# A change to a kernel

A Trainium2 kernel in raw Bass. Each change is traced through the code before it is run; then its result is given, and at the end why.

## The inputs

From the reference program:

~~~python
kernel_name = 'mk_prb_d2_jaxref_r8_78e25d'
~~~

The reference program's inputs, by name, type and shape:

~~~text
L0_attn_x: float32 [8, 256, 256]
L0_attn_Wq: float32 [256, 256]
L0_attn_Wk: float32 [256, 256]
L0_attn_Wv: float32 [256, 256]
L0_attn_Wo: float32 [256, 256]
L0_ffn_gate_w: float32 [8, 256]
L0_ffn_shared_wg: float32 [352, 256]
L0_ffn_shared_wu: float32 [352, 256]
L0_ffn_shared_wd: float32 [256, 352]
L0_ffn_exp_wg: float32 [8, 176, 256]
L0_ffn_exp_wu: float32 [8, 176, 256]
L0_ffn_exp_wd: float32 [8, 256, 176]
L1_attn_W_d_q: float32 [85, 256]
L1_attn_b_d_q: float32 [85]
L1_attn_q_norm_g: float32 [85]
L1_attn_q_norm_b: float32 [85]
L1_attn_W_u_q: float32 [256, 85]
L1_attn_b_u_q: float32 [256]
L1_attn_W_d_kv: float32 [136, 256]
L1_attn_b_d_kv: float32 [136]
L1_attn_kv_norm_g: float32 [128]
L1_attn_kv_norm_b: float32 [128]
L1_attn_W_u_kv: float32 [384, 128]
L1_attn_b_u_kv: float32 [384]
L1_attn_W_o: float32 [256, 256]
L1_attn_b_o: float32 [256]
L1_ffn_gate_W_packed: int32 [2048, 128]
L1_ffn_gate_scales: float32 [2048, 8]
L1_ffn_up_W_packed: int32 [2048, 128]
L1_ffn_up_scales: float32 [2048, 8]
L1_ffn_down_W_packed: int32 [256, 1024]
L1_ffn_down_scales: float32 [256, 64]
~~~

## The kernel

This version passes the check below. Parts that the changes do not touch are left out, as marked.

~~~python
from contextlib import ExitStack
import concourse.bass as bass
from concourse import mybir
F32 = mybir.dt.float32
F32R = mybir.dt.float32r
BF16 = mybir.dt.bfloat16
F16 = mybir.dt.float16
I32 = mybir.dt.int32
U16 = mybir.dt.uint16
U32 = mybir.dt.uint32
ALU = mybir.AluOpType
ACT = mybir.ActivationFunctionType
AX = mybir.AxisListType
P = 128
D = 256
KD = D // P
BATCHES, SEQ = 8, 256
TOKENS = BATCHES * SEQ
NT = 512
G = TOKENS // NT
EPS = 1e-5
E_FF, N_EXP, SH_FF = 176, 8, 352
T0 = 3
ST_M = [128, 128, SH_FF - 256]
SU_W = SH_FF + N_EXP
HALVES, HG = 2, 2
TT = HG * NT // P
TILES = 23
PAIRS = (TILES + 1) // 2
ROWS = TILES * P
E_CH = E_FF // 2
E_COLS = 2 * 2 * E_FF + 2 * D
ROUTE_SCALE = 2.5
DENOM = float(D) ** 0.5 / SEQ
MLP = 2048
T1 = MLP // P
H, DH, DN, DR = 16, 16, 8, 8
D_Q, D_KV = D // 3, D // 2
C_W = D_Q + D_KV + DR
# ... lines 40 to 47 left out
COLS = 14
O_QKV = 3 * KD * D
# ... lines 50 to 53 left out
O_E = O_SD + T0 * D
W0_COLS = O_E + N_EXP * E_COLS
PIECES0 = [(0, 896), (896, O_SD), (O_SD, O_E)] + [(O_E + e * E_COLS, O_E + (e + 1) * E_COLS) for e in range(N_EXP)]
R_MASK = P
R_DESC = R_MASK + N_EXP * TT
R_START = R_DESC + N_EXP
R_COLS = R_START + 24
ROUTE_STEPS = 31
# ... lines 62 to 68 stand in the diff
A_O = A_UKV + 2 * D
WA_COLS = A_O + KD * D
NS = 4
STAGE = E_COLS
EARLY, TURN_W = 13, 15
# ... lines 74 to 86 stand in the diff
                       mask_c, route_c, q4, s4, x1s, w4s, xs0, xs1, ys0, ys1, out):
    ctx = ExitStack()
    with ctx:
        def sb(name, shape, dt, where=ctx):
            return where.enter_context(nc.sbuf_tensor(name, shape, dt))
        def sem(name):
            return ctx.enter_context(nc.semaphore(name))
# ... lines 94 to 103 left out
        epsb = sb("epsb", [P, 1], F32)
# ... lines 105 to 107 left out
        w_at = sb("w_at", [1, HALVES, 24], I32)
        yg = sb("yg", [P, 2, D], F32)
# ... lines 110 to 113 left out
        xc = sb("xc", [P, KD, NT], F32)
# ... lines 115 to 133 left out
        c0 = ExitStack()
        cl = ExitStack()
        late = sb("late", [P, 2 * O_QKV], F32, cl)
# ... lines 137 to 144 left out
        sign = sb("sign", [P, QW], U16, c0)
        code = sb("code", [P, 2, QW], U16, c0)
        scl = sb("scl", [P, 2, QW], F32, c0)
        scl_h = sb("scl_h", [P, 2, QW], BF16, c0)
        w4h = sb("w4h", [P, 2, QW], F32R, c0)
        w4l = sb("w4l", [P, 2, QW], F32R, c0)
        unit = sb("unit", [P, 1], F32, c0)
# ... lines 152 to 158 stand in the diff
        total = sb("total", [P, 2, TT], F32, c0)
        filled = sb("filled", [P, 3, N_EXP], F32, c0)
        place_f = sb("place_f", [P, 2, TT], F32, c0)
        xn = sb("xn", [P, 4, D], F32, c0)
        lgt1 = sb("lgt1", [P, NT], F32, c0)
# ... lines 164 to 173 left out
        bc = sb("bc", [P, C_W], F32, c1)
        bv = sb("bv", [P, D], F32, c1)
        gb = sb("gb", [P, COLS], F32, c1)
        bqc = sb("bqc", [P, 2, KD], F32, c1)
        bout = sb("bout", [P, KD], F32, c1)
        spreadf = sb("spreadf", [P, P], F32, c1)
        ident = sb("ident", [P, P], BF16, c1)
        maskq = sb("maskq", [P, P], BF16, c1)
        maskk = sb("maskk", [P, P], BF16, c1)
# ... lines 183 to 213 left out
        acc = ctx.enter_context(nc.psum_tensor("acc", [P, KD, NT], F32))
# ... lines 215 to 220 left out
        s_const = sem("constants_in")
        s_bc = sem("latent_biases_in")
# ... lines 223 to 235 left out
        s_lgt, s_lg, s_sig, s_rt, s_pfx = map(sem, ("logit_rows", "logits", "scores", "route_steps", "counts"))
        s_disp = [sem(f"rows_out{i}") for i in range(2)]
        s_xs = [sem(f"rows_in{i}") for i in range(2)]
        s_tx, s_xth, s_xtl = map(sem, ("rows_turned", "rows_hi", "rows_split"))
        s_egu, s_sil, s_eh, s_eth, s_hth, s_htl, s_ey, s_yo = map(
# ... lines 241 to 247 stand in the diff
        s_res = sem("residual")
# ... lines 249 to 251 left out
        s_bits, s_sclh, s_scll, s_code, s_w4 = map(
            sem, ("bit_steps", "scales_hi", "scales_split", "codes", "w4_parts"))
        s_w4out, s_w4in = [sem(f"w4_stored{i}") for i in range(2)], [sem(f"w4_in{i}") for i in range(len(W4_CUTS))]
# ... lines 255 to 293 left out
        def count_bank(h):
            return (pv, acc[:, 0, N_EXP * TT:])[h]
        def x_parts(g):
            return (xh, xl) if g % 2 == 0 else (xh1, xl1)
        def gate_bank(t):
# ... lines 299 to 310 stand in the diff
            return pair_of(q) if q % TILES % 2 or q % TILES == TILES - 1 else None
        def pair_of(q):
            return PAIRS * (q // TILES) + q % TILES // 2
        def pair_tiles(pp):
# ... lines 315 to 321 stand in the diff
            a = 2 * (pp % PAIRS)
# ... lines 323 to 329 left out
        half = O_QKV // 2
        pieces = [(w0[:, a:a + half], wqh[:, a:a + half], wql[:, a:a + half]) for a in (0, half)]
# ... lines 332 to 336 left out
        def staged(n):
# ... lines 338 to 357 stand in the diff
            def tokens_in(g):
                sp.dma_start(token_rows(g), xtok[:, 4 * g:4 * g + 4, :]).then_inc(s_tok[g], 16)
            def piece(n):
                if NS <= n < EARLY:
                    sp.wait_ge(s_wlo[n % 2], lo_of[n % 2].index(n - NS) + 1)
                sp.dma_start(staged(n), pieces[n][0]).then_inc(s_stage[n % NS], 16)
            def x_in(n):
                src = xT[:, :, n * NT:(n + 1) * NT] if n < G else x1_at(n - G)
                sp.dma_start(xg(n), src).then_inc(s_x[n % 2], 16)
            def x1_out(g):
                sp.wait_ge(s_res, g + 1)
                if g:
                    sp.wait_ge(s_out, 16 * g)
                sp.dma_start(x1_at(g), xg(g)).then_inc(s_out, 16)
# ... lines 372 to 379 left out
            def w4_out(k):
                sp.wait_ge(s_w4, 2 * (k + 1))
                for i, src in enumerate((w4h, w4l)):
                    sp.dma_start(w4_at(w4s[i], k // 2, k % 2), src[:, k % 2, :].bitcast(F32)).then_inc(s_w4out[k % 2], 16)
                if k % 2 and k // 2 + 2 < NQ:
# ... lines 385 to 391 stand in the diff
                h = pp // PAIRS
                if pp % PAIRS == 0:
                    sp.wait_ge(s_disp[h], 16 * 2 * TT)
# ... lines 395 to 399 left out
                sp.dma_start(rows_in[:, b:b + pair_tiles(pp), :], pair_rows(xs_d[h], pp)).then_inc(s_xs[pp % 2], 16)
            def rows_store(pp):
                sp.wait_ge(s_yo, pp + 1)
                b = 2 * (pp % 2)
                sp.dma_start(pair_rows(ys_d[pp // PAIRS], pp), rows_out[:, b:b + pair_tiles(pp), :]).then_inc(
                    s_yd[pp % 2], 16)
# ... lines 406 to 411 stand in the diff
            piece(1)
            tokens_in(1)
            piece(2)
            piece(3)
            x_in(0)
            piece(4)
            piece(5)
            tokens_in(2)
            tokens_in(3)
# ... lines 421 to 433 stand in the diff
                sp.wait_ge(s_wlo[i], len([n for n in lo_of[i] if n < EARLY]))
# ... lines 435 to 452 stand in the diff
            for q in range(HALVES * TILES):
# ... lines 454 to 456 left out
                if turned is not None and turned + 2 < HALVES * PAIRS:
# ... lines 458 to 492 stand in the diff
                    def q_slots(part):
# ... lines 494 to 512 left out
            for n in range(G, 2 * G + 1):
                if n > G:
# ... lines 515 to 517 left out
                    if n + 1 < 2 * G:
# ... lines 519 to 524 stand in the diff
            def prod(o, lo_hi_w, x_hi, x_lo, first, last):
# ... lines 526 to 529 left out
            def ln_mean(n):
                m = n - G
                pe.wait_ge(s_cadd, 4 * (m + 1))
                if n > G:
                    pe.wait_ge(s_vb, 2 * m)
                for k in range(KD):
                    mm = pe.matmul(ln_bank(n), ones[:, :], xg(n)[:, k, :], start=k == 0, stop=k == KD - 1)
                mm.then_inc(s_mean, 1)
# ... lines 538 to 544 left out
                pe.wait_ge(s_xh, n - G + 1)
# ... lines 546 to 552 stand in the diff
                    mm = pe.transpose(back_bank(c)[:, k * P:(k + 1) * P], back_rows(c)[:, 1, k * P:(k + 1) * P], identf[:, :])
                mm.then_inc(s_cbt, 1)
            def down(tile_no, col, rows, last, first=False):
                pe.wait_ge(s_hl, tile_no + 1)
                th, tl = h_parts(tile_no)
                for m in range(KD):
                    s = slice(col + m * P, col + (m + 1) * P)
                    mm = prod(acc[:, m, :], (wh[0:rows, s], wl[0:rows, s]), th[0:rows, :], tl[0:rows, :],
                              first, last)
                mm.then_inc(s_dn, 1)
# ... lines 563 to 572 left out
            def turn_logits(h):
                pe.wait_ge(s_lgt, HG * (h + 1))
                if h:
                    pe.wait_ge(s_res, G)
                for i in range(TT):
                    mm = pe.transpose(logit_bank(h)[:, i * N_EXP:(i + 1) * N_EXP],
                                      logit_part(i // 4)[:, i % 4 * P:(i % 4 + 1) * P],
                                      identf[ST_M[2]:ST_M[2] + N_EXP, ST_M[2]:ST_M[2] + N_EXP])
                mm.then_inc(s_lg, 1)
            def counts(h):
                pe.wait_ge(s_rt, ROUTE_STEPS * h + 12)
                if h == 0:
                    pe.wait_ge(s_const, 32)
                n = N_EXP * TT
                pe.matmul(count_bank(h)[:, 0:n], rc[:, 0:P], rt[:, 4, :], start=True, stop=True, skip_group_check=True)
                pe.matmul(count_bank(h)[:, n:2 * n], ones[:, :], rt[:, 4, :], start=True, stop=True,
                          skip_group_check=True).then_inc(s_pfx, 1)
            def qkv(g, m, j):
                which, bank, done = ((2, (0, 3), s_v), (1, (1, 0), s_k), (0, (2, 1), s_q))[j]
                if g and m == 0 and j != 1:
                    pe.wait_ge(s_h, T0 * g - (j == 0))
# ... lines 594 to 603 left out
                mm.then_inc(done, 1)
# ... lines 605 to 632 left out
            def turn_rows(pp):
# ... lines 634 to 636 left out
                else:
                    pe.wait_ge(s_h, T0 * G)
                for t in range(pair_tiles(pp)):
                    for k in range(KD):
                        mm = pe.transpose(ring[2][:, t * D + k * P:t * D + (k + 1) * P],
# ... lines 642 to 648 stand in the diff
                pe.wait_ge(s_xtl, pp + 1)
# ... lines 650 to 652 left out
                for k in range(KD):
                    tok = slice(t * D + k * P, t * D + (k + 1) * P)
                    xi, xo = hh[:, pp % 2, tok], hl[:, pp % 2, tok]
                    cols = bass.ds(at + (O_E + k * 2 * E_FF), 2 * E_FF)
# ... lines 657 to 670 left out
            def expert_out(q, at):
# ... lines 672 to 676 left out
                for c in range(2):
                    tok = slice(c * P, (c + 1) * P)
                    gi, go = hth[0:E_CH, q % 2, tok], htl[0:E_CH, q % 2, tok]
                    cols = bass.ds(at + (O_E + 4 * E_FF + c * D), D)
# ... lines 681 to 683 left out
                mm.then_inc(s_ey, 1)
# ... lines 685 to 688 left out
            qkv(0, 0, 0)
# ... lines 690 to 699 stand in the diff
                    pe.wait_ge(s_wlo[0], 2)
# ... lines 701 to 710 stand in the diff
                shared_down(g, 1)
                if g < G - 1:
                    qkv(g + 1, 0, 0)
                else:
                    for i in range(2):
                        pe.wait_ge(s_wlo[i], len([n for n in lo_of[i] if n < EARLY]))
                    turn_rows(0)
                shared_down(g, 2)
            at = [None] * HALVES * TILES
# ... lines 720 to 730 stand in the diff
                    turn_gated(q - 1)
                if q == 0:
# ... lines 733 to 743 stand in the diff
            turn_gated(HALVES * TILES - 1)
            for q in (HALVES * TILES - 2, HALVES * TILES - 1):
                expert_out(q, at[q])
# ... lines 747 to 887 left out
                mm.then_inc(s_ao, 1)
# ... lines 889 to 895 stand in the diff
            for g in range(G):
# ... lines 897 to 904 stand in the diff
                    half1(g, t, 0).then_inc(s_gate, 1)
                def up1(t):
                    n = T0 * G + g * T1 + t
                    pe.wait_ge(s_h, n)
                    half1(g, t, 1).then_inc(s_gu, 1)
# ... lines 910 to 918 stand in the diff
                gate1(0)
# ... lines 920 to 953 left out
                if g < G - 1:
                    back(4 * g + 7)
                    pe.wait_ge(s_cadd, 4 * g + 8)
# ... lines 957 to 1030 left out
        def _(a):
            def ln_square(n):
                a.wait_ge(s_xc, n - G + 1)
                a.activation(sq[:, :, :], xc[:, :, :], ACT.Square).then_inc(s_sq, 1)
# ... lines 1035 to 1037 left out
            def ln_hi(n):
                a.wait_ge(s_xn, n - G + 1)
                a.wait_ge(s_gu, T0 * G + T1 * (n - G))
                a.activation(xh[:, :, :], xc[:, :, :], ACT.Copy).then_inc(s_xh, 1)
            def weights(*which):
                for n in which:
                    a.wait_ge(s_stage[n % NS], 16 * (n // NS + 1))
                    if n == TURNED:
                        a.wait_ge(s_turnw, 3)
                    a.activation(pieces[n][1], staged(n), ACT.Copy).then_inc(s_whi, 1)
            def scales_hi(n):
                a.wait_ge(s_scl[n % 2], 16 * (n // 2 + 1))
                a.activation(scl_h[:, n % 2, :], scl[:, n % 2, :], ACT.Copy, scale=F4_UNIT).then_inc(s_sclh, 1)
# ... lines 1051 to 1055 left out
            def split_h(n, rows):
                a.wait_ge(s_h, n + 1)
                if n >= 3:
                    a.wait_ge(s_dn, h_before(n) + 1)
                if n < T0 * G and n % T0 == 1:
                    a.wait_ge(s_oproj, n // T0 + 1)
                a.activation(h_parts(n)[0][0:rows, :], hf[0:rows, n % 2, :], ACT.Copy).then_inc(s_hh, 1)
            def token_std(g):
                a.wait_ge(s_bx, 8 * (g + 1))
                a.activation(sdx[:, g, :], mvx[:, g, :, 1], ACT.Sqrt, bias=epsb[:, :]).then_inc(s_sdx, 1)
            def tokens_hi(g):
                for k in range(KD):
                    a.wait_ge(s_xt, KD * g + k + 1)
                    if g >= 2 and k == 0:
                        a.wait_ge(s_gu, T0 * (g - 1))
                    a.activation(x_parts(g)[0][:, k, :], acc[:, k, :], ACT.Copy).then_inc(s_xh0, 1)
            def logit_rows(g):
                rows = slice(ST_M[2], ST_M[2] + N_EXP)
                a.wait_ge(s_gu, T0 * (g + 1))
# ... lines 1075 to 1077 left out
            def scores_of(h):
                a.wait_ge(s_lg, h + 1)
                if h:
                    a.wait_ge(s_rt, ROUTE_STEPS * h)
                a.activation(rt[:, 0, :], logit_bank(h)[:, 0:N_EXP * TT], ACT.Sigmoid).then_inc(s_sig, 1)
# ... lines 1083 to 1099 left out
            def gated_hi(q):
# ... lines 1101 to 1103 left out
                if q >= 2:
                    a.wait_ge(s_ey, q - 1)
                a.activation(hth[0:E_CH, q % 2, :], turned_bank(q), ACT.Copy).then_inc(
                    s_hth, 1)
            def expert_rows(pp):
                n = pair_tiles(pp)
                a.wait_ge(s_ey, TILES * (pp // PAIRS) + 2 * (pp % PAIRS) + n)
                if pp >= 2:
                    a.wait_ge(s_yd[pp % 2], 16 * (pp // 2))
# ... lines 1113 to 1135 stand in the diff
                        logit_rows(g)
                    activate(n, ring[gate_bank(t)], ST_M[t], ACT.Silu)
                    if t:
                        split_h(n - 1, ST_M[t - 1])
                    if g < 2:
# ... lines 1141 to 1155 stand in the diff
                if turned_in(q) is not None:
                    rows_hi(turned_in(q))
                if q >= 1:
                    gated_hi(q - 1)
                if q == 0:
# ... lines 1161 to 1182 stand in the diff
                a.wait_ge(s_bn, 8 * (nb + 1))
                a.activation(cstd[:, :], mv[:, :, 1], ACT.Sqrt, bias=epsb[:, :]).then_inc(s_cstd, 1)
            def affine_latents(nb):
                if nb == 0:
                    a.wait_ge(s_const, 16 * 9)
                a.wait_ge(s_ctr, nb + 1)
                for w, rows in ((0, D_QR), (1, P)):
                    a.activation(ctf[0:rows, w, :], ring[2][0:rows, w * SEQ:(w + 1) * SEQ], ACT.Identity,
                                 scale=gb[0:rows, 2 * w:2 * w + 1], bias=gb[0:rows, 2 * w + 1:2 * w + 2]).then_inc(s_ct, 1)
# ... lines 1192 to 1194 left out
            def q_first(nb):
# ... lines 1196 to 1198 left out
                else:
                    for done in s_slot:
                        a.wait_ge(done, SLOTS * nb)
# ... lines 1202 to 1207 left out
            def k_first(nb):
                a.wait_ge(s_qkv, 3 * nb + 2)
                for m in range(KD):
                    a.activation(kp[:, 0, m, :], ring[2][:, m * SEQ:(m + 1) * SEQ], ACT.Identity,
                                 bias=gb[:, C_BK + m:C_BK + m + 1]).then_inc(s_k0, 1)
# ... lines 1213 to 1215 left out
            def activate1(n):
                a.wait_ge(s_gate, n - T0 * G + 1)
# ... lines 1218 to 1244 left out
            for g in range(G):
                b0, b1 = 2 * g, 2 * g + 1
                tile = lambda t: T0 * G + g * T1 + t
                gelu = lambda t: activate1(tile(t))
                hi = lambda t: split_h(tile(t), P)
                def probs_e(nb, *fills):
                    for f in fills:
                        exponentials(nb, f)
# ... lines 1253 to 1258 stand in the diff
                hi(0)
# ... lines 1260 to 1321 left out
        def _(pool):
            def low(dst, src, hi):
                return pool.tensor_tensor(dst, src, hi.bitcast(F32), ALU.subtract)
            def split_h(n, rows):
                pool.wait_ge(s_hh, n + 1)
                th, tl = h_parts(n)
                low(tl[0:rows, :], hf[0:rows, n % 2, :], th[0:rows, :]).then_inc(s_hl, 1)
            def weights(*which):
                for n in which:
                    pool.wait_ge(s_whi, n + 1)
                    low(pieces[n][2], staged(n), pieces[n][1]).then_inc(s_wlo[1], 1)
            def w4_parts(k):
                n = k // 2
                pool.wait_ge(s_code, k + 1)
                pool.wait_ge(s_scll, n + 1)
                if k >= 2:
                    pool.wait_ge(s_w4out[k % 2], 32 * n)
                w = code[:, k % 2, :].bitcast(F16)
                pool.tensor_tensor(w4h[:, k % 2, :], w, scl_h[:, n % 2, :], ALU.mult).then_inc(s_w4, 1)
                pool.tensor_tensor(w4l[:, k % 2, :], w, scl[:, n % 2, :], ALU.mult).then_inc(s_w4, 1)
            def rows_out_to(h, *tiles):
                pool.wait_ge(s_rt, ROUTE_STEPS * h + 28)
                pool.wait_ge(s_fill[h], 16)
                for i in tiles:
                    for a in range(2):
                        pool.indirect_dma_start(xs_d[h][:, :], bass.IndirectOffsetOnAxis(ap=slot[:, h, a, i:i + 1], axis=0),
                                                tokens(HG * h + i // 4, i % 4), None).then_inc(s_disp[h], 16)
            def rows_back(c):
                h, i = c // TT, c % TT
                if i == 0:
                    for done in s_yd:
                        pool.wait_ge(done, 16 * PAIRS // 2 * (h + 1))
                if c == 0:
                    for done in s_fill:
# ... lines 1356 to 1367 stand in the diff
            weights(5)
            split_h(1, ST_M[1])
            split_h(2, ST_M[2])
# ... lines 1371 to 1392 stand in the diff
            w4_parts(7)
# ... lines 1394 to 1409 stand in the diff
                pool.wait_ge(s_w4out[i], 32 * NQ)
# ... lines 1411 to 1469 left out
        def _(v):
# ... lines 1471 to 1479 left out
            def ln_inverse(n, *quarters):
                for i in quarters:
                    v.wait_ge(s_std, n - G + 1)
                    cols = slice(i * P, (i + 1) * P)
                    v.reciprocal(std_of(n)[:, cols], std_of(n)[:, cols]).then_inc(s_rstd, 1)
            def ln_scale(n):
                v.wait_ge(s_rstd, 4 * (n - G + 1))
                v.tensor_tensor(xc[:, :, :], xc[:, :, :], std_of(n)[:, :].unsqueeze(1).to_broadcast([P, KD, NT]),
                                ALU.mult).then_inc(s_xn, 1)
            def ln_lo(n):
                v.wait_ge(s_xh, n - G + 1)
                sub(xl[:, :, :], xc[:, :, :], xh[:, :, :]).then_inc(s_xl, 1)
            def weights(*which):
                for n in which:
                    v.wait_ge(s_whi, n + 1)
                    sub(pieces[n][2], staged(n), pieces[n][1]).then_inc(s_wlo[0], 1)
# ... lines 1496 to 1520 left out
            def choose(h, a):
# ... lines 1522 to 1543 left out
            def shares(h):
# ... lines 1545 to 1555 left out
            def offsets(h):
# ... lines 1557 to 1575 left out
            def positions(h):
# ... lines 1577 to 1591 left out
            def owners(h):
                r = ROUTE_STEPS * h
                past = rt[0:1, 4:7, :].rearrange("p a b -> p (a b)").rearrange("p (j e) -> p j e", e=N_EXP)
                v.tensor_tensor(past, rc[0:1, R_START:R_START + 24].unsqueeze(2).to_broadcast([1, 24, N_EXP]),
                                filled[0:1, 2:3, :].to_broadcast([1, 24, N_EXP]), ALU.is_ge).then_inc(s_rt, 1)
                v.wait_ge(s_rt, r + 29)
                v.tensor_reduce(rt[0:1, 3, 0:24], past, AX.X, ALU.add).then_inc(s_rt, 1)
                v.wait_ge(s_rt, r + 30)
                v.tensor_scalar(w_at[0:1, h, :], rt[0:1, 3, 0:24], float(N_EXP - 1), float(E_COLS), ALU.min,
                                ALU.mult).then_inc(s_rt, 1)
            def attention(g, m):
# ... lines 1603 to 1605 left out
                if g and m == 0:
                    v.wait_ge(s_hl, T0 * g)
                v.tensor_tensor(vfl[:, m, :], ring[(1, 0)[m]][:, :], vs[:, m, :], ALU.mult).then_inc(s_kv, 1)
                v.wait_ge(s_kv, n + 1)
                for b in range(NT // SEQ):
                    cols = slice(b * SEQ, (b + 1) * SEQ)
# ... lines 1612 to 1620 left out
            def residual(g):
                v.wait_ge(s_dn, T0 * (g + 1))
# ... lines 1623 to 1637 left out
                    s_htl, 1)
# ... lines 1639 to 1652 stand in the diff
                                ALU.add).then_inc(s_cadd, 1)
            def turn_weights():
# ... lines 1655 to 1658 left out
                v.tensor_tensor(own, own, part(1), ALU.mult).then_inc(s_turnw, 1)
# ... lines 1660 to 1666 stand in the diff
                    v.wait_ge(s_code, k)
# ... lines 1668 to 1672 left out
                if j == 0:
# ... lines 1674 to 1679 stand in the diff
                v.tensor_tensor(code[:, j, :], mag[:, :], sign[:, :], ALU.bitwise_or).then_inc(s_code, 1)
            def gated(n, bank, rows):
                v.wait_ge(s_act, n + 1)
                if n % T0 == 0:
                    v.wait_ge(s_vhl, 2 * (n // T0) + 2)
                if n >= 2:
                    v.wait_ge(s_hl, n - 1)
                v.tensor_tensor(hf[0:rows, n % 2, :], act[0:rows, n % 2, :], bank[0:rows, :],
# ... lines 1688 to 1693 stand in the diff
            tokens_lo(0)
            token_stats(1)
            token_norm(1)
            weights(2)
            v.wait_ge(s_prep, SETUP0)
            for g in range(G):
# ... lines 1700 to 1715 stand in the diff
                    gated(g * T0 + t, ring[gate_bank(t) + 1], ST_M[t])
# ... lines 1717 to 1719 left out
                    if g == 0 and t == 1:
                        weights(6)
# ... lines 1722 to 1724 left out
                    if g == 1 and t == 0:
                        weights(8)
                    if g == 1 and t == 1:
# ... lines 1728 to 1740 stand in the diff
                        codes(5)
# ... lines 1742 to 1745 left out
            for q in range(HALVES * TILES):
# ... lines 1747 to 1753 left out
                if q == 2:
                    choose(1, 1)
                if q == 3:
                    shares(1)
                if q == 5:
                    offsets(1)
                if q == 6:
# ... lines 1761 to 1786 stand in the diff
            def gated1(n):
# ... lines 1788 to 1790 left out
            def bias_latents(nb):
                v.wait_ge(s_cps, nb + 1)
                if nb == 0:
                    v.wait_ge(s_bc, 16)
# ... lines 1795 to 1820 left out
            tiles = lambda bank: bank[:, :].rearrange("p (t n) -> p t n", t=2)
            both = lambda ap: ap.unsqueeze(1).to_broadcast([P, 2, ap.shape[1]])
            def turn_bias():
                v.wait_ge(s_const, 16 * 9)
                v.tensor_tensor(bqc[:, :, :], gb[:, C_BQ:C_BQ + 4].rearrange("p (i m) -> p i m", i=2),
                                gb[:, C_COS:C_COS + 4].rearrange("p (i m) -> p i m", i=2), ALU.mult).then_inc(s_turnw, 1)
# ... lines 1827 to 1897 left out
            for g in range(G):
# ... lines 1899 to 2009 left out
                for j in range(KD):
                    last = v.scalar_tensor_tensor(out=xg(g)[:, j, :], in0=acc[:, j, :], scalar=bout[:, j:j + 1],
                                                  in1=xg(g)[:, j, :], op0=ALU.add, op1=ALU.add)
                last.then_inc(s_res, 1)
def _layouts(i):
# ... lines 2015 to 2020 left out
    def tiles(w, n):
# ... lines 2022 to 2025 left out
    def expert(e):
        gate_up = rows2(np.concatenate([a["L0_ffn_exp_wg"][e].T, a["L0_ffn_exp_wu"][e].T], 1))
        down = np.zeros((P, 2, D), f)
# ... lines 2029 to 2061 left out
    cols = np.zeros((P, COLS), f)
# ... lines 2063 to 2070 left out
    down = a["L1_ffn_down_W_packed"].T[:, perm].reshape(8, P, D).transpose(1, 0, 2).reshape(P, 4, QW)
# ... lines 2072 to 2113 left out
~~~

## The check

Each version is built for the chip and then run in the instruction-level simulator with its race detector on. The run must end, and the outputs must be finite and agree with the reference within bounds. A version can fail by a data race, a semaphore race, a deadlock, NaN or inf, wrong values, a read of memory that it has not written, or a refusal by the build. The simulator fills memory that was never written with NaN and refuses most reads of bytes that still belong to an earlier tile. The race detector takes semaphore waits and drains, with what follows from them, as order. Queue order serves between TensorE's matmuls and transposes, except in the row-tile case below; on another engine it does not order a compute instruction's write after an earlier compute instruction's read, whatever the distance. It also counts as data races, when nothing orders them, two engines on one PSUM bank and 32-partition quadrant, reads included; two matmuls from different row tiles of one tiling mode into one bank and quadrant; and two Pool instructions in which different Q7 cores both read or both write the same 16 partitions, the cores being counted from each operand's start partition. A wait on an engine's compute instruction covers its earlier compute instructions. Most reads of SBUF or PSUM bytes last written under another tensor's name are refused, padding included.

## Change 1, to the kernel above

~~~diff
--- before.py
+++ after.py
@@ -62,7 +62,7 @@
 ROUND = float(2 ** 23 + P - 1)
 O_F4 = 0
 F4 = 2 * KD * P
-O_D4 = 2 * KD * MLP
+W4_TILE = F4 + D
 A_DN = 0
 A_UQ = A_DN + KD * 256
 A_UKV = A_UQ + D
@@ -74,13 +74,9 @@
 QW = 512
 NQ = 3 * MLP // QW
 F4_UNIT = 2.0 ** 14
-DVE_W4 = {4: 6, 8: 7, 10: 8, 12: 9, 14: 10, 20: 11}
-DVE_W4.update({TILES + 1 + 2 * i: 12 + i for i in range(11)})
-DVE_W4[TILES + 22] = 23
-SP_W4 = {4: 5, 8: 6, 11: 7, 14: 8, 17: 9, 20: 10}
-SP_W4.update({TILES + 1 + 2 * i: 11 + i for i in range(11)})
-W4_CUTS = [(0, 4 * F4), (O_D4, O_D4 + 4 * D), (4 * F4, 8 * F4), (O_D4 + 4 * D, O_D4 + 8 * D),
-           (8 * F4, 16 * F4), (O_D4 + 8 * D, O_D4 + 16 * D)]
+W4_AT = {4: 6, 9: 7, 13: 8, 17: 9, 19: 10, 21: 11, 23: 12, 25: 13, 27: 14, 30: 15, 33: 16, 35: 17, 37: 18, 39: 19,
+         41: 20, 43: 21, 44: 22, 45: 23}
+W4_CUTS = [(0, 3), (3, 5), (5, 8), (8, 12), (12, T1)]
 NP = 6
 NE = 4
 def transformer_blocks(nc, xT, xtok, w0, wa, turn_w, biasc, biasv, cols, spread_c, bo, ones_c, ident_c, identb_c,
@@ -152,7 +148,7 @@
         rc = sb("rc", [P, R_COLS], F32, c0)
         bx = sb("bx", [P, 4, 6], F32, c0)
         mvx = sb("mvx", [P, G, 4, 2], F32, c0)
-        sdx = sb("sdx", [P, G, 4], F32, c0)
+        sdx = sb("sdx", [P, G + 1, 4], F32, c0)
         rsx = sb("rsx", [P, G, 4], F32, c0)
         pick = sb("pick", [P, 2, N_EXP * TT], F32, c0)
         best = sb("best", [P, 2, TT], F32, c0)
@@ -241,7 +237,7 @@
             sem, ("expert_gate_up", "expert_activated", "expert_gated", "expert_turned", "expert_hi", "expert_split",
                   "expert_down", "expert_rows"))
         s_yd = [sem(f"expert_rows_out{i}") for i in range(2)]
-        s_gat = [sem(f"rows_back{i}") for i in range(3)]
+        s_gat = [sem(f"rows_back{i}") for i in range(4)]
         s_cw, s_cbt, s_cadd = map(sem, ("rows_weighted", "rows_back_turned", "routed_added"))
         s_gu, s_act, s_h, s_hh, s_hl, s_dn = map(
             sem, ("gate_up", "activated", "gated", "h_hi", "h_split", "h_used"))
@@ -299,12 +295,12 @@
             return 2 * ((t + 1) % 2)
         def back_rows(c):
             extra = ex[:, :, :].rearrange("p a (b d) -> p a b d", d=D)
-            return {1: extra[:, 0, :, :], 2: extra[:, 1, :, :]}.get(c, yg[:, :, :])
+            return {1: extra[:, 0, :, :], 2: extra[:, 1, :, :], 3: xn[:, 0:2, :]}.get(c, yg[:, :, :])
         def turned_in(q):
             i = q % TILES
-            if i % 2 and i // 2 + 1 < PAIRS:
+            if i % 2 == 0 and i // 2 + 1 < PAIRS:
                 return pair_of(q) + 1
-            if q == TILES - 1:
+            if q == TILES - 2:
                 return PAIRS
             return None
         def pair_done(q):
@@ -315,7 +311,7 @@
             first = 2 * (pp % PAIRS)
             return min(2, TILES - first)
         xs_d, ys_d = (xs0, xs1), (ys0, ys1)
-        rows_in = late[:, 0:4 * D].rearrange("p (b d) -> p b d", d=D)
+        rows_in = late[:, 4 * D:8 * D].rearrange("p (b d) -> p b d", d=D)
         rows_out = act[:, :, :].rearrange("p a (b d) -> p (a b) d", d=D)
         gates = hf[:, :, :].rearrange("p a (b d) -> p (a b) d", d=D)
         def pair_rows(dram, pp):
@@ -338,20 +334,20 @@
             if n < EARLY:
                 return stage[:, n % NS, 0:pieces[n][0].shape[1]]
             half = WA_COLS // 2
-            return (late[:, 4 * D:4 * D + half], late[:, 4 * D + half:4 * D + 2 * half],
+            return (late[:, 8 * D:8 * D + half], xc[:, :, :].rearrange("p k t -> p (k t)")[:, 0:half],
                     sq[:, :, :].rearrange("p k t -> p (k t)")[:, 0:3 * D])[n - EARLY]
         lo_of = {0: list(range(0, TURN_W, 2)), 1: list(range(1, TURN_W, 2))}
         def w0k(off, width, k, a, b):
             return slice(off + k * width + a, off + k * width + b)
         def w4_at(dst, n, j):
             c = n % 6
+            tiled = dst.rearrange("p (t c) -> p t c", t=T1)
             if c < 4:
                 q = 2 * (n // 6) + c // 2
-                tiles = dst[:, O_F4:O_F4 + T1 * F4].rearrange("p (t b d) -> p t b d", t=T1, b=2 * KD)
+                tiles = tiled[:, :, 0:F4].rearrange("p t (b d) -> p t b d", d=P)
                 return tiles[:, 4 * q:4 * q + 4, KD * (c % 2) + j, :]
-            v = dst[:, O_D4:O_D4 + T1 * D].rearrange("p (c j d) -> p c j d", c=T1 // 2, j=2)
             q = 2 * (n // 6) + c - 4
-            return v[:, 2 * q:2 * q + 2, j, :]
+            return tiled[:, 4 * q + j:4 * q + 4:2, F4:W4_TILE]
         block = ctx.enter_context(nc.Block())
         @block.sync
         def _(sp):
@@ -385,7 +381,7 @@
                     codes_in(k // 2 + 2)
                     scales_in(k // 2 + 2)
             def w4_load(c):
-                a, b = W4_CUTS[c]
+                a, b = (t * W4_TILE for t in W4_CUTS[c])
                 for i, dst in enumerate((wh, wl)):
                     sp.dma_start(dst[:, a:b].bitcast(F32), w4s[i][:, a:b]).then_inc(s_w4in[c], 16)
             def rows_load(pp):
@@ -406,6 +402,11 @@
             def clear(h):
                 rows = xs_d[h].rearrange("(t p) d -> p t d", p=P)
                 sp.dma_start(rows, yg[:, 0, :].unsqueeze(1).to_broadcast([P, TILES, D])).then_inc(s_fill[h], 16)
+            def small_in():
+                sp.dma_start(bc[:, :], biasc.partition_broadcast(P)).then_inc(s_bc, 16)
+                for t, src in ((bv[:, :], biasv.partition_broadcast(P)), (gb[:, :], cols), (bout[:, :], bo), (spreadf[:, :], spread_c), (ident[:, :], identb_c.bitcast(BF16)),
+                               (maskq[:, :], mask_c[0].bitcast(BF16)), (maskk[:, :], mask_c[1].bitcast(BF16))):
+                    sp.dma_start(t, src).then_inc(s_const, 16)
             tokens_in(0)
             piece(0)
             sp.dma_start(identf[:, :], ident_c).then_inc(s_ident, 16)
@@ -421,13 +422,13 @@
             for t, src in ((ones, ones_c), (rc, route_c)):
                 sp.dma_start(t[:, :], src).then_inc(s_const, 16)
             x_in(1)
-            piece(6)
+            for n in range(6, 11):
+                piece(n)
+            x1_out(0)
+            piece(11)
+            piece(12)
             sp.wait_ge(s_zero, 1)
-            piece(7)
-            piece(8)
-            x1_out(0)
-            for n in range(9, EARLY):
-                piece(n)
+            clear(0)
             sp.wait_ge(s_out, 16)
             x_in(2)
             for i in range(2):
@@ -435,18 +436,17 @@
             for n in range(2):
                 codes_in(n)
                 scales_in(n)
-            clear(0)
             x1_out(1)
             w4_out(0)
+            w4_out(1)
             sp.wait_ge(s_out, 16 * 2)
             x_in(3)
-            w4_out(1)
             clear(1)
             w4_out(2)
             x1_out(2)
-            w4_out(3)
             sp.wait_ge(s_out, 16 * 3)
             x_in(4)
+            w4_out(3)
             rows_load(0)
             rows_load(1)
             w4_out(4)
@@ -458,35 +458,39 @@
                     rows_load(turned + 2)
                 if q >= 3 and pair_done(q - 3) is not None:
                     rows_store(pair_done(q - 3))
-                if q in SP_W4:
-                    w4_out(SP_W4[q])
+                if q == 1:
+                    w4_out(5)
+                if q - 3 in W4_AT:
+                    w4_out(W4_AT[q - 3])
                 if q == 2:
                     x1_out(3)
                 if q == 4:
                     sp.wait_ge(s_out, 16 * G)
                     x_in(5)
                 if q == 6:
+                    small_in()
+                if q == TILES + 1:
                     sp.wait_ge(s_oproj, G)
                     sp.wait_ge(s_dn, T0 * G)
                     for i in range(2):
-                        sp.wait_ge(s_w4out[i], 32 * 2)
+                        sp.wait_ge(s_w4out[i], 32 * 5)
                     w4_load(0)
+                if q == TILES + 13:
+                    sp.wait_ge(s_ey, TILES + N_EXP)
+                    for i in range(2):
+                        sp.wait_ge(s_w4out[i], 32 * 6)
+                    w4_load(1)
                 if q == TILES:
                     for n in range(EARLY, TURN_W + 1):
                         piece(n)
             rows_store(HALVES * PAIRS - 2)
             rows_store(HALVES * PAIRS - 1)
-            w4_out(22)
-            w4_out(23)
+            sp.wait_ge(s_ey, HALVES * TILES)
+            for k in range(21, 2 * NQ):
+                w4_out(k)
             for i in range(2):
                 sp.wait_ge(s_w4out[i], 32 * NQ)
-            sp.dma_start(bc[:, :], biasc.partition_broadcast(P)).then_inc(s_bc, 16)
-            for t, src in ((bv[:, :], biasv.partition_broadcast(P)), (gb[:, :], cols), (bout[:, :], bo), (spreadf[:, :], spread_c), (ident[:, :], identb_c.bitcast(BF16)),
-                           (maskq[:, :], mask_c[0].bitcast(BF16)), (maskk[:, :], mask_c[1].bitcast(BF16))):
-                sp.dma_start(t, src).then_inc(s_const, 16)
-            sp.wait_ge(s_ey, HALVES * TILES)
-            for c in range(1, len(W4_CUTS)):
-                w4_load(c)
+            w4_load(2)
             def place(nb):
                 for m in range(KD):
                     rows = slice(8 * m, 8 * m + 8)
@@ -519,6 +523,9 @@
                         x_in(n + 1)
                 if n < 2 * G:
                     place(2 * (n - G))
+                    if n == G:
+                        w4_load(3)
+                        w4_load(4)
                     place(2 * (n - G) + 1)
         @block.tensor
         def _(pe):
@@ -546,7 +553,9 @@
             def back(c):
                 pe.wait_ge(s_cw, 2 * (c + 1))
                 if c == 0:
-                    pe.wait_ge(s_sig, HALVES)
+                    pe.wait_ge(s_rt, ROUTE_STEPS * HALVES)
+                elif c < 4:
+                    pe.wait_ge(s_cadd, c // 2 * 2)
                 else:
                     pe.wait_ge(s_cadd, c)
                 for k in range(KD):
@@ -642,7 +651,7 @@
                                           rows_in[:, 2 * (pp % 2) + t, k * P:(k + 1) * P], identf[:, :])
                 mm.then_inc(s_tx, 1)
             def expert_at(q):
-                return pe.value_load(w_at[0:1, q // TILES, q % TILES:q % TILES + 1], min_val=0,
+                return pe.value_load(w_at[0:1, q // TILES, q % TILES:q % TILES + 1], min_val=E_COLS if q % TILES >= N_EXP else 0,
                                      max_val=(N_EXP - 1) * E_COLS)
             def expert_in(q, at):
                 pp, t = pair_of(q), q % TILES % 2
@@ -690,10 +699,10 @@
             for g in range(G):
                 qkv(g, 0, 1)
                 qkv(g, 0, 2)
+                if g == 2:
+                    counts(0)
                 if g < G - 1:
                     turn_tokens(g + 1)
-                if g == 2:
-                    turn_logits(0)
                 for j in range(3):
                     qkv(g, 1, j)
                 if g == 0:
@@ -701,10 +710,10 @@
                     pe.wait_ge(s_wlo[1], 2)
                 shared(g, 0)
                 shared(g, 1)
-                if g == 2:
-                    counts(0)
                 shared(g, 2)
                 attn_out(g)
+                if g == 1:
+                    turn_logits(0)
                 if g == 0:
                     pe.wait_ge(s_wlo[0], 3)
                 shared_down(g, 0)
@@ -720,11 +729,11 @@
             pe.wait_ge(s_rt, ROUTE_STEPS)
             at[0] = expert_at(0)
             for q in range(HALVES * TILES):
+                expert_in(q, at[q])
                 if q + 1 < HALVES * TILES:
                     if q + 1 == TILES:
                         pe.wait_ge(s_rt, ROUTE_STEPS * HALVES)
                     at[q + 1] = expert_at(q + 1)
-                expert_in(q, at[q])
                 if turned_in(q) is not None:
                     turn_rows(turned_in(q))
                 if q >= 1:
@@ -733,11 +742,15 @@
                     turn_logits(1)
                 if q == 5:
                     counts(1)
-                if q >= TILES + 8 and (q - TILES - 8) % 2 == 0 and q < TILES + 16:
-                    back((q - TILES - 8) // 2)
+                if q == TILES + 9:
+                    back(0)
+                    back(1)
+                if q == TILES + 12:
+                    back(2)
+                    back(3)
+                if q == TILES + 14:
+                    ln_mean(G)
                 if q == TILES + 16:
-                    ln_mean(G)
-                if q == TILES + 18:
                     ln_var(G)
                 if q >= 2:
                     expert_out(q - 2, at[q - 2])
@@ -889,7 +902,7 @@
             def half1(g, t, half):
                 bank = (pm, pv)[half]
                 for k in range(KD):
-                    c = O_F4 + t * F4 + (KD * half + k) * P
+                    c = t * W4_TILE + (KD * half + k) * P
                     mm = prod(bank[:, :], (wh[:, c:c + P], wl[:, c:c + P]), xh[:, k, :], xl[:, k, :], k == 0,
                               k == KD - 1)
                 return mm
@@ -897,8 +910,10 @@
                 b0, b1 = 2 * g, 2 * g + 1
                 def gate1(t):
                     n = T0 * G + g * T1 + t
-                    if g == 0 and t in (0, 4, 8):
-                        pe.wait_ge(s_w4in[t // 2], 32)
+                    if g == 0:
+                        for c, cut in enumerate(W4_CUTS):
+                            if t == cut[0]:
+                                pe.wait_ge(s_w4in[c], 32)
                     if g == 0 and t == 0:
                         pe.wait_ge(s_yo, HALVES * PAIRS)
                     pe.wait_ge(s_act, n)
@@ -910,9 +925,7 @@
                 def down1(t):
                     if t == 0:
                         pe.wait_ge(s_res, G + g)
-                    if g == 0 and t in (0, 4, 8):
-                        pe.wait_ge(s_w4in[t // 2 + 1], 32)
-                    down(T0 * G + g * T1 + t, O_D4 + t * D, P, t == T1 - 1, t == 0)
+                    down(T0 * G + g * T1 + t, t * W4_TILE + F4, P, t == T1 - 1, t == 0)
                 if g == 0:
                     normed(G)
                     latents(0)
@@ -1113,23 +1126,23 @@
                 bank = (pm, pv)[pp % 2][:, 0:n * D].rearrange("p (t d) -> p t d", t=n)
                 a.activation(rows_out[:, 2 * (pp % 2):2 * (pp % 2) + n, :], bank, ACT.Copy).then_inc(s_yo, 1)
             a.wait_ge(s_prep, 1)
+            a.activation(sdx[:, G, 0:1], epsb[:, :], ACT.Sqrt)
             token_std(0)
-            weights(0)
+            weights(0, 1)
             tokens_hi(0)
-            weights(1)
             token_std(1)
             weights(2)
             for g in range(G):
                 v_scaled(g, 0)
                 if g < G - 1:
                     tokens_hi(g + 1)
-                if g == 2:
-                    scores_of(0)
                 v_scaled(g, 1)
                 if g == 0:
                     weights(3, 4)
                 vhat_hi(g, 0)
                 vhat_hi(g, 1)
+                if g == 3:
+                    scales_hi(2)
                 for t in range(T0):
                     n = g * T0 + t
                     if t == T0 - 1:
@@ -1141,15 +1154,14 @@
                         weights(*(((5,), (6,), (7,)), ((8,), (9,), (10,)))[g][t])
                     if t == T0 - 1:
                         split_h(n, ST_M[t])
-                    if g == 0 and t == 1:
-                        token_std(2)
-                        token_std(3)
+                if g == 0:
+                    token_std(2)
+                    token_std(3)
                 if g == 1:
                     weights(11, 12)
+                    scores_of(0)
                     scales_hi(0)
                     scales_hi(1)
-                if g == 2:
-                    scales_hi(2)
             rows_hi(0)
             for q in range(HALVES * TILES):
                 expert_act(q)
@@ -1161,22 +1173,23 @@
                     scores_of(1)
                 if q == 2:
                     scales_hi(3)
-                if q in DVE_W4 and DVE_W4[q] % 2 == 1 and (DVE_W4[q] + 1) // 2 < NQ:
-                    scales_hi((DVE_W4[q] + 1) // 2)
+                if W4_AT.get(q + 2, 1) % 2 == 0 and q > 2:
+                    scales_hi(W4_AT[q + 2] // 2)
                 if q == TILES + 2:
                     weights(13)
                 if q == TILES + 4:
                     weights(14)
+                if q == TILES + 15:
+                    ln_square(G)
                 if q == TILES + 17:
-                    ln_square(G)
-                if q == TILES + 19:
                     ln_std(G)
+                if q == TILES + 21:
+                    ln_hi(G)
                 if q >= 2 and pair_done(q - 2) is not None:
                     expert_rows(pair_done(q - 2))
             gated_hi(HALVES * TILES - 1)
             expert_rows(HALVES * PAIRS - 2)
             expert_rows(HALVES * PAIRS - 1)
-            ln_hi(G)
             for done in s_yd:
                 a.wait_ge(done, 16 * PAIRS)
             def latents_std(nb):
@@ -1253,6 +1266,8 @@
                 if g == 0:
                     a.wait_ge(s_const, 16 * 9)
                     a.wait_ge(s_res, G)
+                    for done in s_w4out:
+                        a.wait_ge(done, 32 * NQ)
                     a.activation(spread[:, :], spreadf[:, :], ACT.Copy).then_inc(s_spread, 1)
                     latents_std(b0)
                 gelu(0)
@@ -1356,12 +1371,14 @@
                         pool.wait_ge(done, 16)
                 elif c < 3:
                     pool.wait_ge(s_dn, T0 * G)
+                elif c == 3:
+                    pool.wait_ge(s_disp[1], 16 * 2 * TT)
                 else:
-                    pool.wait_ge(s_cbt, 1 if c == 3 else c)
+                    pool.wait_ge(s_cbt, c)
                 for a in range(2):
                     pool.indirect_dma_start(back_rows(c)[:, a, :], None, ys_d[h][:, :],
                                             bass.IndirectOffsetOnAxis(ap=slot[:, h, a, i:i + 1], axis=0)).then_inc(
-                        s_gat[c % 3], 16)
+                        s_gat[c % 4], 16)
             pool.memset(yg[:, :, :], 0.0).then_inc(s_zero, 1)
             weights(1, 3)
             split_h(0, ST_M[0])
@@ -1371,22 +1388,24 @@
             weights(7, 9)
             split_h(3, ST_M[0])
             split_h(4, ST_M[1])
+            split_h(5, ST_M[2])
             weights(11)
-            split_h(5, ST_M[2])
             w4_parts(0)
             w4_parts(1)
+            rows_out_to(0, 0, 1)
             split_h(6, ST_M[0])
+            rows_out_to(0, 2)
+            split_h(7, ST_M[1])
+            rows_out_to(0, 3)
+            split_h(8, ST_M[2])
             w4_parts(2)
-            split_h(7, ST_M[1])
-            split_h(8, ST_M[2])
+            rows_out_to(0, 4, 5)
             w4_parts(3)
-            rows_out_to(0, 0, 1, 2, 3)
             split_h(9, ST_M[0])
-            rows_out_to(0, 4)
+            rows_out_to(0, 6)
             split_h(10, ST_M[1])
-            rows_out_to(0, 5)
+            rows_out_to(0, 7)
             split_h(11, ST_M[2])
-            rows_out_to(0, 6, 7)
             for k in range(4, 7):
                 w4_parts(k)
             rows_out_to(1, 0, 1, 2)
@@ -1394,16 +1413,12 @@
             rows_out_to(1, 3, 4, 5)
             w4_parts(8)
             rows_out_to(1, 6, 7)
-            for k in range(9, 13):
+            for k in range(9, 14):
                 w4_parts(k)
-            rows_back(0)
-            rows_back(1)
-            w4_parts(13)
-            rows_back(2)
+            for c in range(4):
+                rows_back(c)
             weights(13)
-            w4_parts(14)
-            rows_back(3)
-            for k in range(15, 2 * NQ):
+            for k in range(14, 2 * NQ):
                 w4_parts(k)
             pool.wait_ge(s_res, G)
             for i in range(2):
@@ -1639,14 +1654,14 @@
             def weigh_rows(c):
                 h, i = c // TT, c % TT
                 rows = back_rows(c)
-                v.wait_ge(s_gat[c % 3], 32 * (c // 3 + 1))
+                v.wait_ge(s_gat[c % 4], 32 * (c // 4 + 1))
                 v.tensor_scalar(rows[:, 0, :], rows[:, 0, :], share[:, h, 0, i:i + 1], None, ALU.mult).then_inc(s_cw, 1)
                 v.wait_ge(s_cw, 2 * c + 1)
                 v.scalar_tensor_tensor(out=rows[:, 1, :], in0=rows[:, 1, :], scalar=share[:, h, 1, i:i + 1],
                                        in1=rows[:, 0, :], op0=ALU.mult, op1=ALU.add).then_inc(s_cw, 1)
             def add_rows(c):
                 n, i = G + c // 4, c % 4
-                v.wait_ge(s_cbt, c + 1)
+                v.wait_ge(s_cbt, c // 2 * 2 + 2 if c < 4 else c + 1)
                 v.wait_ge(s_x[n % 2], 16 * (n // 2 + 1))
                 to = xg(n)[:, :, i * P:(i + 1) * P]
                 v.tensor_tensor(to, to, back_bank(c).rearrange("p (k t) -> p k t", k=KD),
@@ -1660,7 +1675,7 @@
                 v.tensor_tensor(part(0), part(0), part(2), ALU.mult).then_inc(s_turnw, 1)
                 v.wait_ge(s_turnw, 2)
                 v.tensor_tensor(own, own, part(0), ALU.add).then_inc(s_turnw, 1)
-            def codes(k):
+            def code_bits(k):
                 j, n = k % 2, k // 2
                 v.wait_ge(s_words[n % 2], 16 * (n // 2 + 1))
                 if k:
@@ -1674,6 +1689,8 @@
                     v.wait_ge(s_sclh, n + 1)
                     v.scalar_tensor_tensor(out=scl[:, n % 2, :], in0=scl[:, n % 2, :], scalar=F4_UNIT,
                                            in1=scl_h[:, n % 2, :], op0=ALU.mult, op1=ALU.subtract).then_inc(s_scll, 1)
+            def code_join(k):
+                j = k % 2
                 v.wait_ge(s_bits, 2 * k + 2)
                 if k >= 2:
                     v.wait_ge(s_w4, 2 * (k - 1))
@@ -1688,6 +1705,9 @@
                                 ALU.mult).then_inc(s_h, 1)
             v.memset(epsb[:, :], EPS).then_inc(s_prep, 1)
             v.memset(unit[:, :], 1.0).then_inc(s_prep, 1)
+            def codes(k):
+                code_bits(k)
+                code_join(k)
             token_stats(0)
             token_norm(0)
             weights(0)
@@ -1700,16 +1720,16 @@
                 attention(g, 0)
                 if g < G - 1:
                     tokens_lo(g + 1)
+                if g == 2:
+                    offsets(0)
                 attention(g, 1)
                 vhat_lo(g, 0)
                 vhat_lo(g, 1)
                 if g == 0:
                     weights(4)
                 if g == 2:
-                    codes(1)
-                    choose(0, 0)
-                    choose(0, 1)
-                    shares(0)
+                    positions(0)
+                    owners(0)
                 if g == 3:
                     codes(3)
                 for t in range(T0):
@@ -1728,13 +1748,15 @@
                         weights(10)
                     if g == 1 and t == 2:
                         weights(12)
+                        choose(0, 0)
+                        choose(0, 1)
+                        shares(0)
+                    if g == 2 and t == 0:
                         codes(0)
                     if g == 2 and t == 1:
+                        codes(1)
+                    if g == 2 and t == 2:
                         codes(2)
-                    if g == 2 and t == 2:
-                        offsets(0)
-                        positions(0)
-                        owners(0)
                     if g == 3 and t == 0:
                         codes(4)
                     if g == 3 and t == 1:
@@ -1761,26 +1783,34 @@
                     positions(1)
                 if q == 7:
                     owners(1)
-                if q in DVE_W4:
-                    codes(DVE_W4[q])
+                if q - 1 in W4_AT:
+                    code_join(W4_AT[q - 1])
+                if q in W4_AT:
+                    code_bits(W4_AT[q])
                 if q == TILES + 3:
                     turn_weights()
                 if q == TILES + 4:
                     weights(14)
-                if q >= TILES + 7 and (q - TILES - 7) % 2 == 0 and q < TILES + 15:
-                    weigh_rows((q - TILES - 7) // 2)
-                if q >= TILES + 8 and (q - TILES - 8) % 2 == 0 and q < TILES + 16:
-                    add_rows((q - TILES - 8) // 2)
-                if q == TILES + 17:
+                if TILES + 7 <= q < TILES + 11:
+                    weigh_rows(q - TILES - 7)
+                if q == TILES + 10:
+                    add_rows(0)
+                    add_rows(1)
+                if q == TILES + 13:
+                    add_rows(2)
+                    add_rows(3)
+                if q == TILES + 15:
                     ln_centre(G)
+                if q == TILES + 18:
+                    ln_inverse(G, 0, 1)
+                if q == TILES + 19:
+                    ln_inverse(G, 2, 3)
                 if q == TILES + 20:
-                    ln_inverse(G, 0, 1)
-                if q == TILES + 21:
-                    ln_inverse(G, 2, 3)
+                    ln_scale(G)
                 if q == TILES + 22:
-                    ln_scale(G)
+                    ln_lo(G)
             gated_lo(HALVES * TILES - 1)
-            ln_lo(G)
+            code_join(2 * NQ - 1)
             for i in range(2):
                 v.wait_ge(s_w4out[i], 32 * NQ)
             v.wait_ge(s_res, G)
~~~

### Trace

1. Hunks in order.
- Constants: `W4_TILE`=768, one `W4_AT` table, five `W4_CUTS` by tile; `sdx` gains a row; `s_gat` gets four entries.
- `back_rows(3)` becomes `xn[:, 0:2, :]`; `turned_in` uses even tiles; `rows_in` moves to `late` 4D:8D; staged pieces 13 and 14 move to `late` 8D and to `xc`.
- `w4_at` and `w4_load` interleave gate, up and down per tile.
- SP: pieces, clears, `small_in` at q=6, w4 loads at q=24 and q=36, the others later.
- PE: `back` waits, `expert_at` minimum, counts, logits and back placement, layer-1 columns.
- ACT: scores, scales, stds and layer norm move. Pool: dispatch and `rows_back` order. VectorE: `codes` is split, routing moves earlier, rows and norm move.

2. Sizes. WA_COLS = 512+256+512+512 = 1792, so half is 896. `late` has 2·1536 = 3072 columns; 8D+896 = 2944 fits. `xc` flattened holds 1024, above 896. Growth is 16 bytes of `sdx`, so no sum is needed.

3. Does the new DRAM layout match its reader? For n=4, c=4, q=0, `tiled[:, 4 * q + j:4 * q + 4:2, F4:W4_TILE]` gives tiles 0,2 or 1,3, 256 columns each. n=0,1 give gate/up for tiles 0–3. `half1` reads `t * W4_TILE + (KD * half + k) * P`; `down1` reads `t * W4_TILE + F4`. They agree.

4. Are loads issued before their stores land? Cut (0,3) needs n=0,1,4, so k≤9; the wait is 32·5 per parity. Cut (3,5) needs n=2,3 and n=5, so k≤11; the wait is 32·6. The rest follow 32·NQ. Later stores touch other tiles. `gate1` waits `s_w4in[c]` at each cut start, before that tile's up and down on the same queue.

5. Does an early load overwrite a live expert? Cut (0,3) ends at 2304. O_E depends on hidden constants; shared width 2·(256+712)=1936 plus 768 would put it at 2704. Cut (3,5) ends at 3840, inside expert 0 (to 3920). It waits `s_ey` ≥ TILES+N_EXP = 31. A half has 1024 tokens, so expert 0 owns at most eight tiles, 0..7; the last is q=30. The new `min_val=E_COLS` for later tiles is therefore true as well as useful to range analysis. Closed on that layout.

6. `small_in` at q=6 writes c1 names while c0 is still live. Widths 221+256+14+4+2+128+64+64+64 = 817 floats, which fits the freed `late` 0:4D if c1 begins there; the allocation lines are left out. The vacated first 4D and the moved `rows_in` fit that reading. SP has by then passed `rows_load(0)`, whose `s_disp` wait follows routing. The later ACT write of `spread` gains an explicit wait on all `s_w4out`; VectorE, Pool and SP retain theirs. `counts(0)` waiting 32 on `s_const` precedes `small_in` through `s_pfx`, `s_rt`, `s_disp`, so the seven extra increments cannot satisfy it.

7. Early deadlock? Piece 12 needs lo of 8 (VectorE at g=1,t=0), after `x1_out(0)`, which needs only g=0. VectorE `weights(12)` at g=1,t=2 waits for ACT `weights(11, 12)`, which follows `split_h(5)`; `gated(5)` was already issued. `choose(0,0)` then needs `scores_of(0)` and `turn_logits(0)`, both independent of VectorE's later `residual(1)`. `counts(0)` on PE needs step 12, from `shares(0)`. `offsets(0)` follows it. No cycle.

8. Pool in g=2: `w4_parts(0)` and `w4_parts(1)` precede `split_h(6)`. They need codes 0 and 1, at t=0 and t=1. `gated(7)` needs `s_hl`≥6 (split 5); `gated(8)` needs split 6, after codes 1. Row dispatch needs step 28, from `positions(0)` ahead of the t loop, and `s_fill[0]`, now cleared early. It closes.

9. `token_std(2)` and `(3)` move behind `split_h(2)`, which waits `gated(2)`. Would `token_norm(2)` at t<2 deadlock? Its site is in lines left out; a site after `gated(2)` is safe. No shown line makes a cycle.

10. Expert-phase codes. ACT scales for even k at q+2: q=11→4, 17→5, 21→6, 25→7, 31→8, 35→9, 39→10, 42→11, with 3 at q=2. Scale n needs `w4_out(2n-3)`: n=6 needs k=9 at SP q=20; n=11 needs k=19 at SP q=42, and the last `rows_store` ahead of it, at q=41, needs only rows issued by ACT before that point. Joins: k=16 at q=34 needs `w4_parts(14)`, after `rows_back`, which needs pair 11 stored at SP q=25. The tail: join 22 and bits 23 at q=45, join 23 after the loop, SP 21–23 last. Counts agree.

11. Row return. `rows_back(3)` overwrites `xn` after `s_disp[1]` reaches 256; earlier Pool waits cover PE use. Semaphores `c % 4` with wait `32 * (c // 4 + 1)` give 32 for c=0..3. `weigh_rows` reads them at q=30..33.

12. `back(0)` and `back(1)` now run together: for c=1 the wait is `s_cadd`≥0. Do they share bytes? `back_bank(c)` is left out; it takes c, and `add_rows(0)` waits for `s_cbt` 2, as needed when two halves share one bank. If both mapped to the same columns the values would be wrong, but no printed line shows that. For c=2, `s_cadd`≥2 frees both.

13. `xc` reuse: VectorE `weights(14)` at q=27 reads `xc`; `ln_centre` at q=38 writes it. The chain `s_cadd`→`ln_mean`→`s_mean` covers the earlier VectorE reads, if `ln_centre` waits the mean as its data need. ACT's read is behind `s_whi`. `ln_square` into `sq` waits `s_xc`. `ln_hi` at q=44 waits `s_gu` T0·G, so layer-0 readers of `xh` are finished.

14. The extra ACT `Sqrt` reads `epsb` after `s_prep`≥1, its memset; row G of `sdx` is never read.

15. No shown fault stands. The riskiest access is the early `w4_load(1)` over expert 0, closed by `sp.wait_ge(s_ey, TILES + N_EXP)` with the minimum; residual doubt lies with hidden PSUM bank choices. Forecast: a pass.

Verdict before the run: it passes the check (chance of passing: 73 in 100).

### Result

The version passed the check. It also gave the right result on a Trainium2 chip.

## Why change 1 passed

A near version failed with a data race:

~~~text
PsumBankConflict: PSUM bank conflict (core 0): DVE READ(acc) and the earlier PE WRITE(acc) both use PSUM bank 0, partitions 0-31, and nothing orders them: the earlier instruction is PE instruction #994 and engine DVE is only synchronized with PE instructions through #992.
Prior Instruction I-3316 :  PE Matmult out=[dt.float32@acc_set+384:[[1024, 128], [1, 128]]] in=[dt.float32@identf_set:[[128, 128], [1, 128]], dt.float32@ex_set+384:[[1024, 128], [1, 128]]] start_tensor_calc=True stop_tensor_calc=True is_transpose=True tile_size=(128, 128) tile_position=(0, 0)  update:S[rows_back_turned]++1
[cut]
~~~

From that version to this one:

~~~diff
--- before.py
+++ after.py
@@ -556,5 +556,5 @@
                     pe.wait_ge(s_rt, ROUTE_STEPS * HALVES)
                 elif c < 4:
-                    pe.wait_ge(s_cadd, c - 1)
+                    pe.wait_ge(s_cadd, c // 2 * 2)
                 else:
                     pe.wait_ge(s_cadd, c)
@@ -743,6 +743,10 @@
                 if q == 5:
                     counts(1)
-                if TILES + 9 <= q < TILES + 13:
-                    back(q - TILES - 9)
+                if q == TILES + 9:
+                    back(0)
+                    back(1)
+                if q == TILES + 12:
+                    back(2)
+                    back(3)
                 if q == TILES + 14:
                     ln_mean(G)
@@ -1263,4 +1267,6 @@
                     a.wait_ge(s_const, 16 * 9)
                     a.wait_ge(s_res, G)
+                    for done in s_w4out:
+                        a.wait_ge(done, 32 * NQ)
                     a.activation(spread[:, :], spreadf[:, :], ACT.Copy).then_inc(s_spread, 1)
                     latents_std(b0)
@@ -1656,5 +1662,5 @@
             def add_rows(c):
                 n, i = G + c // 4, c % 4
-                v.wait_ge(s_cbt, c + 1)
+                v.wait_ge(s_cbt, c // 2 * 2 + 2 if c < 4 else c + 1)
                 v.wait_ge(s_x[n % 2], 16 * (n // 2 + 1))
                 to = xg(n)[:, :, i * P:(i + 1) * P]
@@ -1788,6 +1794,10 @@
                 if TILES + 7 <= q < TILES + 11:
                     weigh_rows(q - TILES - 7)
-                if TILES + 10 <= q < TILES + 14:
-                    add_rows(q - TILES - 10)
+                if q == TILES + 10:
+                    add_rows(0)
+                    add_rows(1)
+                if q == TILES + 13:
+                    add_rows(2)
+                    add_rows(3)
                 if q == TILES + 15:
                     ln_centre(G)
~~~

The easiest place to break is the routed-row return, where `back(1)` is issued with `pe.wait_ge(s_cadd, c // 2 * 2)` equal to 0, so nothing holds it behind `add_rows(0)`. What protects it is `v.wait_ge(s_cbt, c // 2 * 2 + 2 if c < 4 else c + 1)`: `add_rows(0)` and `add_rows(1)` both wait for 2, so VectorE reads only after both transposes have finished. `back(2)` and `back(3)` wait `s_cadd` ≥ 2, after both reads.

The near version had `v.wait_ge(s_cbt, c + 1)`, so `add_rows(0)` waited for 1 while `back(1)` also waited for 0. The message fits: the PE write is #994, a transpose from `ex_set+384` (row buffer of c=1, k=1) into `acc_set+384`, which is bank 0, columns 384 to 511. VectorE was ordered only through #992, ahead of both transposes of `back(1)`; the message does not name the reader, but `add_rows(1)` waited for 2, which covers #994, so `add_rows(0)` is the add left exposed. `back(2)` there waited only for 1, so `add_rows(1)` had the same exposure if `back_bank(2)`, which is left out, lies in that bank (not run alone). The ACT wait on `s_w4out`, also added between the two versions, has no part in this message.

The rule is the Trainium skill's PSUM page and the check: two engines on one bank and quadrant conflict, even on different columns. The chip run gave the right result.

The trace in hindsight. The forecast was right. Step 12 decided it: it read the wait of 0 for c=1, the `s_cbt` wait of 2 and the `s_cadd` wait of 2 for c=2, and noted that these are needed if two halves share a bank. Step 12 left the columns open; the message shows c=1, k=1 at columns 384 to 511 of bank 0, and the passing run settles that the two do not spoil each other. Step 15 ranked `w4_load(1)` riskiest, although the near failure was in the row return. Steps 5 and 6 rested on left-out layout (`O_E`, the start of c1), and step 9 on an unseen site of `token_norm`; the pass settles these in the simulator, with a right result on the chip.

To carry over. When a change lets two TensorE writes into one PSUM bank run without a wait between them, check that the first reader on another engine waits for both writes, and that the next write waits for both reads, even if the columns differ.
